# A change to a kernel

A Trainium2 kernel in raw Bass. Each change is traced through the code before it is run; then its result is given, and at the end why.

## The inputs

The reference program's inputs, by name, type and shape:

~~~text
L0_attn_x: float32 [2, 512, 256]
L0_attn_w_project: float32 [768, 256]
L0_attn_w_out: float32 [256, 256]
L0_ffn_router_w: float32 [8, 256]
L0_ffn_shared_gate: float32 [176, 256]
L0_ffn_shared_up: float32 [176, 256]
L0_ffn_shared_down: float32 [256, 176]
L0_ffn_w_gate: float32 [8, 176, 256]
L0_ffn_w_up: float32 [8, 176, 256]
L0_ffn_w_down: float32 [8, 256, 176]
L1_attn_q_kernel: float32 [256, 256]
L1_attn_k_kernel: float32 [256, 64]
L1_attn_v_kernel: float32 [256, 64]
L1_attn_out_kernel: float32 [256, 256]
L1_ffn_gate_w: float32 [8, 256]
L1_ffn_w_gate: float32 [8, 256, 176]
L1_ffn_w_up: float32 [8, 256, 176]
L1_ffn_w_down: float32 [8, 176, 256]
L1_ffn_shgate_w: float32 [256]
L1_ffn_shw_gate: float32 [256, 352]
L1_ffn_shw_up: float32 [256, 352]
L1_ffn_shw_down: float32 [352, 256]
L2_attn_w_aq: float32 [4, 4, 256, 128]
L2_attn_w_ak: float32 [4, 256, 128]
L2_attn_w_av: float32 [4, 256, 128]
L2_attn_w_ao: float32 [4, 4, 128, 256]
L2_ffn_W0: float32 [1024, 256]
L2_ffn_bias0: float32 [1024]
L2_ffn_W1: float32 [256, 1024]
L2_ffn_bias1: float32 [256]
L3_attn_W_K: float32 [16, 128, 256]
L3_attn_W_Q: float32 [16, 128, 256]
L3_attn_W_V: float32 [16, 128, 256]
L3_attn_W_O: float32 [256, 2048]
L3_ffn_W1: float32 [1024, 256]
L3_ffn_b1: float32 [1024]
L3_ffn_W2: float32 [256, 1024]
L3_ffn_b2: float32 [256]
~~~

## The kernel

This version passes the check below. Parts that the changes do not touch are left out, as marked.

~~~python
from contextlib import ExitStack
import numpy as np
import concourse.bass as bass
from concourse import mybir
F32 = mybir.dt.float32
BF16 = mybir.dt.bfloat16
F16 = mybir.dt.float16
ALU = mybir.AluOpType
ACT = mybir.ActivationFunctionType
AX = mybir.AxisListType
P = 128
B = 2
SEQ = 512
TOK = B * SEQ
D = 256
DC = D // P
NT = TOK // P
TPB = SEQ // P
HD = 16
NH = 16
GH = 4
NG = NH // GH
KV1 = 4
DH = 128
KV2 = 4
E = 8
IE = 176
HS0 = 176
HS1 = 352
NF = 1024
LN_EPS = 1e-5
RMS_EPS = 1e-6
MASKED = -1e30
BLK = 6
KQ = BLK * HD
QMAX = 7.0
ROUND = 1.5 * 2 ** 23
N_CONST = 11
def build(nc, W, out):
    ctx = ExitStack()
    with ctx:
        def sb(name, shape, dt=F32):
            return ctx.enter_context(nc.sbuf_tensor(name, shape, dt))
        def sem(name):
            return ctx.enter_context(nc.semaphore(name))
        X = sb("X", [P, NT, D])
        XN = sb("XN", [P, NT, D])
        XNT = sb("XNT", [P, DC, TOK])
# ... lines 49 to 51 left out
        PT = sb("PT", [P, 2, TPB, SEQ])
# ... lines 53 to 78 left out
        PS = [ctx.enter_context(nc.psum_tensor(f"bank{i}", [P, 512], F32)) for i in range(8)]
# ... lines 80 to 82 left out
        S = R2[:, 4096:6144].rearrange("p (m d) -> p m d", m=NT)
# ... lines 84 to 86 left out
        OE = [R2[:, 7168 + 512 * b:7680 + 512 * b] for b in range(2)]
# ... lines 88 to 97 left out
        STK = [ptf[:, 1536 * i:1536 * i + 1536].bitcast(BF16).rearrange("p (h k e) -> p h k e", k=BLK, e=HD)
               for i in range(2)]
        RES = ptf[:, 3072:3584]
# ... lines 101 to 105 left out
        UM = TPB * GH
# ... lines 107 to 110 left out
        MT = [W1[:, 256 * b:256 * b + 256].bitcast(BF16)[0:3 * GH, :] for b in range(B)]
# ... lines 112 to 127 left out
        eu1 = W2[:, DC * H1:2 * DC * H1].rearrange("p (c n) -> p c n", c=DC)
        ed1 = W2[:, 2 * DC * H1:2 * DC * H1 + 14 * D].rearrange("p (m n) -> p m n", m=14)
        wa = W2[:, 0:2048]
        wb = W2[:, 2048:4096]
        rope2 = W2[:, 4096:5120].rearrange("p (s t) -> p s t", s=2)
        tern = W2[:, 5120:7168].bitcast(BF16)
        absw = W2[:, 7168:9216]
        bout = W2[:, 10240:10240 + D]
        ta = tern[:, 0:2048].rearrange("p (c n) -> p c n", c=DC)
        tb = tern[:, 2048:4096].rearrange("p (m n) -> p m n", m=8)
        r1b = R1[:, :].bitcast(BF16)
        xb0 = r1b[:, 0:2048].rearrange("p (c t) -> p c t", c=DC)
        he0 = r1b[:, 2048:2048 + 11 * 512].rearrange("p (m t) -> p m t", m=11)
        hs0 = R1[:, 4096:5120].rearrange("p (m t) -> p m t", m=2)
        act01 = [R1[:, 5120 + 512 * i:5632 + 512 * i] for i in range(2)]
        prod01 = [R1[:, 6144 + 512 * i:6656 + 512 * i] for i in range(2)]
        h1 = R1[:, 7168:7168 + 14 * 512].rearrange("p (m t) -> p m t", m=14)
        fpost = [R1[:, 14336 + 256 * i:14592 + 256 * i] for i in range(2)]
        gpost = [R1[:, 14848 + 256 * i:15104 + 256 * i] for i in range(2)]
        fpost16 = [R1[:, 15360 + 128 * i:15488 + 128 * i].bitcast(F16) for i in range(2)]
        h2 = R1[:, 7168:7168 + 2048].bitcast(F16).rearrange("p (m t) -> p m t", m=8)
        x16 = R2[:, 0:1024].bitcast(F16).rearrange("p (c t) -> p c t", c=DC)
        wparts = W2[:, 4096:10240].bitcast(BF16)
        wap = wparts[:, 0:3 * 2048].rearrange("p (s c n) -> p s c n", s=3, c=DC)
        wbp = wparts[:, 3 * 2048:6 * 2048].rearrange("p (s m n) -> p s m n", s=3, m=8)
        wres = ptf[:, 0:2048]
        xp3 = R2[:, 0:3072].bitcast(BF16).rearrange("p (s c t) -> p s c t", s=3, c=DC)
        h3p = r1b[:, 6144:6144 + 3 * 4096].rearrange("p (s m t) -> p s m t", s=3, m=8)
        h3f = [R1[:, 9216 + 512 * i:9728 + 512 * i] for i in range(4)]
        xres = ptf[:, 0:2048]
        y3 = R1[:, 12288:14336].rearrange("p (m d) -> p m d", m=NT)
        ld = {k: sem(f"loaded_{k}") for k in
              ("x", "identf", "const", "attn0", "ffn0", "ffn0cast", "attn1", "ffn1", "wo2", "wo3", "ffn2", "ffn3", "stored")}
        const_made = sem("const_made")
        var_ready, rstd_ready, xn_ready = sem("var_ready"), sem("rstd_ready"), sem("xn_ready")
        xnt_ps, xnt_ready = sem("xnt_ps"), sem("xnt_ready")
        dve_step, pool_step = sem("dve_step"), sem("pool_step")
        logit_ps, logit_sub, logit_exp, comb_ready, comb_ps, comb_sb = (
            sem(n) for n in ("logit_ps", "logit_sub", "logit_exp", "comb_ready", "comb_ps", "comb_sb"))
        qkv_ps, part1, res1, part2, stk_ready, v_stored = (
            sem(n) for n in ("qkv_ps", "part1", "res1", "part2", "stk_ready", "v_stored"))
        stk_ps, stk_act, stk_dve = sem("stk_ps"), sem("stk_act"), sem("stk_dve")
        part2q = sem("part2q")
        rms_sq, rms_rstd, rot_ready = sem("rms_sq"), sem("rms_rstd"), sem("rot_ready")
        qk_scaled, rot_sin, rot_cos = sem("qk_scaled"), sem("rot_sin"), sem("rot_cos")
        smax_ps, smax_used, nm_step, nm_ready, nm_ps, nm_sb = (
            sem(n) for n in ("smax_ps", "smax_used", "nm_step", "nm_ready", "nm_ps", "nm_sb"))
        nm_row = [sem(f"nm_row_{b}") for b in range(B)]
        coreb = [{k: sem(f"{k}_{l}") for k in
                  ("st_ps", "pb_ready", "pv_ps", "oe_ready", "tk_ps", "otok_done", "vs_ready", "den")} for l in range(2)]
        corea = [{k: sem(f"{k}_{l + 2}") for k in
                  ("s_ps", "nm", "e_ready", "rinv", "p_ready", "pt_ps", "pt_sb", "o_ps", "o_used",
                   "pj_ps", "pj_used", "wqk", "wv", "rope_a", "rope_b", "k_used", "v_used")} for l in range(2)]
        ot_ps, ot_sb, out_ps, s_ready = sem("ot_ps"), sem("ot_sb"), sem("out_ps"), sem("s_ready")
        xb_ready, parts_ready = sem("xb_ready"), sem("parts_ready")
        ffn = [{k: sem(f"{k}_{l}") for k in
                ("gu_ps", "act", "prod", "part2", "h", "y_ps", "f", "g", "mul", "xup")} for l in range(4)]
        abs_max, abs_all, tern_cnt, tern_all, q_max, q_all, fin = (
            sem(n) for n in ("abs_max", "abs_all", "tern_cnt", "tern_all", "q_max", "q_all", "fin"))
        HID0 = [(128 * m, 128) for m in range(11)]
        SH0 = [(0, HS0 // 2), (HS0 // 2, HS0 // 2)]
        HID1 = [(128 * m, min(128, H1 - 128 * m)) for m in range(14)]
        ORDER01 = ((0, 1, 2, 3, 11, 4, 5, 6, 7, 8, 12, 9, 10), tuple(range(14)))
        LN_PAIRS = NT // 2
        STACK_BANK = (2, 0)
        FIRST_BANKS = (3, 7, 4, 5)
        SCORE_BANK, OUT_BANK, TURN_BANK = (0, 1, 2, 5), 4, 6
        KV2_STEPS = {0: ("q", 0), 2: ("k", 0), 4: ("v", 0), 5: ("q", 1), 6: ("k", 1), 7: ("v", 1)}
        KV_STEPS = {1: ("q", 0), 3: ("k", 0), 4: ("v", 0), 5: ("q", 1), 6: ("k", 1), 7: ("v", 1)}
        Q_STEPS = {2: ("q", 0), 6: ("q", 1)}
        TILES = B * TPB
        def head_plan(l):
            hb = 1 if l == 3 else NH // KV2
            kv = KV_STEPS if l == 3 else KV2_STEPS
            plan = [kv if h == hb - 1 else Q_STEPS for h in range(hb)]
            return hb, NH // hb, plan
        block = ctx.enter_context(nc.Block())
        @block.sync
        def _(sp):
            for m in range(NT):
                sp.dma_start(X[:, m, :], W["x"][m]).then_inc(ld["x"], 16)
            n_const = 0
            for t, s in ((identf, "identf"), (identb, "identb"), (mask_qk, "mask_qk"), (mask_kq, "mask_kq"),
                         (sel1, "sel1"), (rw0, "rw0"), (rw1, "rw1"),
                         (rope1, "rope1"), (bias2, "bias2"), (bias3, "bias3"), (desc, "desc")):
                dst = t[tuple(slice(None) for _ in t.shape)]
                sp.dma_start(dst, W[s]).then_inc(ld["identf" if s == "identf" else "const"], 16)
                n_const += 1
                if s == "identf":
                    sp.dma_start(wqkv0, W["wqkv0"]).then_inc(ld["attn0"], 16)
                    sp.dma_start(wo0, W["wo0"]).then_inc(ld["attn0"], 16)
            assert n_const == N_CONST
            for t, s in ((sg0, "sg0"), (su0, "su0"), (sd0, "sd0")):
                sp.dma_start(t, W[s]).then_inc(ld["ffn0"], 16)
            def maxima_rows(g, b):
                sp.wait_ge(nm_sb, g * B + b + 1)
                for h in range(GH):
                    dst = qstk[KQ:KQ + 3, bass.ds(g * GH + h, 1), b * SEQ:(b + 1) * SEQ]
                    sp.dma_start(dst, MT[b][3 * h:3 * h + 3, :].unsqueeze(1)).then_inc(nm_row[b], 16)
            maxima_rows(0, 0)
            with sp.Fori(0, NG - 1) as g:
                maxima_rows(g, 1)
                maxima_rows(g + 1, 0)
            maxima_rows(NG - 1, 1)
            sp.wait_ge(out_ps, NT)
            sp.dma_start(wqkv1, W["wqkv1"]).then_inc(ld["attn1"], 16)
            sp.dma_start(wo1, W["wo1"]).then_inc(ld["attn1"], 16)
            sp.wait_ge(ffn[0]["y_ps"], NT)
            for t, s in ((eg1, "eg1"), (eu1, "eu1"), (ed1, "ed1")):
                sp.dma_start(t, W[s]).then_inc(ld["ffn1"], 16)
            for l in (2, 3):
                ca = corea[l - 2]
                wq, wk, wv = W[f"wq{l}"], W[f"wk{l}"], W[f"wv{l}"]
                hb, iters, plan = head_plan(l)
                sp.wait_ge(out_ps, NT * l)
                sp.dma_start(wqkv23[:, 0], wq[0]).then_inc(ca["wqk"], 16)
                sp.dma_start(wqkv23[:, 1], wk[0]).then_inc(ca["wqk"], 16)
                sp.dma_start(wqkv23[:, 2], wv[0]).then_inc(ca["wv"], 16)
                sp.dma_start(wo23, W[f"wo{l}"]).then_inc(ld[f"wo{l}"], 16)
                sp.wait_ge(ffn[l - 1]["y_ps"], NT)
# ... lines 248 to 253 left out
                sp.dma_start(bout, W[f"bout{l}"]).then_inc(ld[f"ffn{l}"], 16)
                npj = sum(len(x) for x in plan)
                with sp.Fori(0, iters - 1) as i:
                    for h in range(hb):
                        last = h == hb - 1
                        sp.wait_ge(ca["pj_ps"], i * npj + 2 * h + (5 if last and hb == 1 else 6))
                        sp.dma_start(wqkv23[:, 0], wq[i * hb + h + 1]).then_inc(ca["wqk"], 16)
                        if last:
                            sp.dma_start(wqkv23[:, 1], wk[i + 1]).then_inc(ca["wqk"], 16)
                            if hb == 1:
                                sp.wait_ge(ca["pj_ps"], i * npj + 6)
                            sp.dma_start(wqkv23[:, 2], wv[i + 1]).then_inc(ca["wv"], 16)
                for h in range(hb - 1):
                    sp.wait_ge(ca["pj_ps"], (iters - 1) * npj + 2 * h + 6)
                    sp.dma_start(wqkv23[:, 0], wq[NH - hb + h + 1]).then_inc(ca["wqk"], 16)
            for m in range(NT):
                sp.wait_ge(fin, m // 2 + 1)
# ... lines 271 to 273 left out
        def _(pool):
            steps = [0]
            def own(ins):
                steps[0] += 1
                ins.then_inc(pool_step, 1)
                pool.wait_ge(pool_step, steps[0])
            pool.memset(mhalf[:, :], -0.5).then_inc(const_made, 1)
            pool.wait_ge(const_made, 1)
            def ln_rstd(l):
                pool.wait_ge(var_ready, l + 1)
                own(pool.tensor_scalar(rstd[:, :], mv[:, :, 1], LN_EPS, None, ALU.add))
                pool.tensor_tensor(rstd[:, :], rstd[:, :], mhalf[:, 0:NT], ALU.pow).then_inc(rstd_ready, 1)
            def stack_part2(l, m, nq, nk):
                pool.wait_ge(res1, NT * l + m + 1)
                stk = STK[m % 2]
                res = RES[:, 0:(nq + nk) * HD].rearrange("p (h e) -> p h e", e=HD)
                k = res[:, nq:nq + nk].unsqueeze(2).broadcast_to([P, nk, 2, HD])
                pool.tensor_copy(stk[:, nq:nq + nk, 1:5:3, :], k).then_inc(part2, 1)
            def rotate_sin(m):
                pool.wait_ge(qk_scaled, m + 1)
                if m >= 2:
                    pool.wait_ge(rot_ready, m - 1)
                n, hf, v, c = NH + KV1, HD // 2, QK1[:, m, 0:320].rearrange("p (h e) -> p h e", e=HD), rot_c[m % 2]
                sin = rope1[:, 1, m % TPB, :].unsqueeze(1).broadcast_to([P, n, HD])
                pool.tensor_tensor(c[:, :, 0:hf], v[:, :, hf:], sin[:, :, 0:hf], ALU.mult)
                pool.tensor_tensor(c[:, :, hf:], v[:, :, 0:hf], sin[:, :, hf:], ALU.mult).then_inc(rot_sin, 1)
# ... lines 300 to 329 left out
            def rms(b):
                pool.wait_ge(rms_sq, 2 * TPB * (b + 1))
                q, k = small[:, 16 + TPB * b:16 + TPB * (b + 1)], small[:, 24 + TPB * b:24 + TPB * (b + 1)]
                own(pool.tensor_scalar(q, small[:, TPB * b:TPB * (b + 1)], 1.0 / D, RMS_EPS, ALU.mult, ALU.add))
                own(pool.tensor_scalar(k, small[:, 8 + TPB * b:8 + TPB * (b + 1)], 1.0 / (KV1 * HD), RMS_EPS,
                                       ALU.mult, ALU.add))
                qk = small[:, 16:32].rearrange("p (s m) -> p s m", s=2)[:, :, TPB * b:TPB * (b + 1)]
                half = mhalf[:, 0:2 * TPB].rearrange("p (s m) -> p s m", s=2)
                pool.tensor_tensor(qk, qk, half, ALU.pow).then_inc(rms_rstd, 1)
# ... lines 339 to 348 left out
            ca = corea[0]
            hb, iters, plan = head_plan(2)
            def rope_add(n, dst):
                pool.wait_ge(ca["rope_a"], n + 1)
                pool.tensor_tensor(dst, ropet, ropeu, ALU.add).then_inc(ca["pj_used"], 1)
            def rope_body(i, last):
                k = 0
                npj = sum(1 for x in plan for s in x.values() if s[0] != "v")
                for h in range(hb):
                    for u in range(TILES):
                        ev = plan[h].get(u)
                        if ev and ev[0] != "v" and not (last and h == hb - 1):
                            rope_add(i * npj + 4 + k, (qs if ev[0] == "q" else ks)[ev[1]])
                            k += 1
            k = 0
# ... lines 364 to 384 left out
        def _(pe):
            mm, tr = pe.matmul, pe.transpose
            def ln_transpose(l):
                if l == 0:
                    pe.wait_ge(ld["identf"], 16)
                for k in range(LN_PAIRS):
                    pe.wait_ge(xn_ready, NT * l + 2 * k + 2)
                    for m in range(2):
                        for c in range(DC):
                            ins = tr(PS[k][:, (m * DC + c) * P:(m * DC + c + 1) * P],
                                     XN[:, 2 * k + m, c * P:(c + 1) * P], identf[:, :])
                    ins.then_inc(xnt_ps, 1)
            def router(l, rw, n):
                if l == 0:
                    pe.wait_ge(ld["const"], 16 * (N_CONST - 1))
                pe.wait_ge(xnt_ready, LN_PAIRS * (l + 1))
                for m in range(NT):
                    for c in range(DC):
                        ins = mm(PS[7][:, m * 16:m * 16 + n], XNT[:, c, m * P:(m + 1) * P], rw[:, c, :],
                                 start=c == 0, stop=c == DC - 1)
                ins.then_inc(logit_ps, 1)
            def router_transpose(l, n):
                pe.wait_ge(comb_ready, l + 1)
                for m in range(NT):
                    ins = tr(PS[6][:, :].bitcast(BF16)[0:n, m * P:(m + 1) * P], comb[:, m, 0:n], identb[:, :])
                ins.then_inc(comb_ps, 1)
            def stack_transpose(l, m, nh):
                pe.wait_ge(stk_ready, NT * l + m + 1)
                if l == 1 and m == 0:
                    pe.wait_ge(qk_scaled, 3)
                for k in range((nh + 7) // 8):
                    if m >= 1:
                        if k < 2:
                            pe.wait_ge(stk_act, 2 * NT * l + 2 * (m - 1) + k + 1)
                        else:
                            pe.wait_ge(stk_dve, 2 * NT * l + ((nh + 7) // 8 - 2) * (m - 1) + k - 1)
                    for h in range(8 * k, min(nh, 8 * k + 8)):
                        ins = tr(PS[STACK_BANK[l] + k][:, :].bitcast(BF16)[0:KQ, (h % 8) * P:(h % 8 + 1) * P],
                                 STK[m % 2][:, h].rearrange("p k e -> p (k e)"), identb[:, :])
                    ins.then_inc(stk_ps, 1)
            def project01(l):
                nh = NH + (NH if l == 0 else KV1)
                pe.wait_ge(ld[f"attn{l}"], 32)
                if l == 0:
                    for m in range(NT):
                        if m >= 2:
                            pe.wait_ge(res1, m - 1)
                        for c in range(DC):
                            mm(PS[6 * (m % 2)][:, :], XNT[:, c, m * P:(m + 1) * P], wqkv0[:, c, 0:512],
                               start=c == 0, stop=c == DC - 1)
                        if m >= 2:
                            pe.wait_ge(v_stored, m - 1)
                        if m == 1:
                            pe.wait_ge(logit_sub, 1)
                        for c in range(DC):
                            ins = mm(PS[(1, 7)[m % 2]][:, 0:256], XNT[:, c, m * P:(m + 1) * P], wqkv0[:, c, 512:768],
                                     start=c == 0, stop=c == DC - 1)
                        ins.then_inc(qkv_ps, 1)
                        if m >= 1:
                            stack_transpose(0, m - 1, nh)
                    stack_transpose(0, NT - 1, nh)
                else:
                    pe.wait_ge(xnt_ready, 2 * LN_PAIRS)
                    for m in range(NT):
                        for c in range(DC):
                            ins = mm(PS[m][:, 0:384], XNT[:, c, m * P:(m + 1) * P], wqkv1[:, c, :],
                                     start=c == 0, stop=c == DC - 1)
                        ins.then_inc(qkv_ps, 1)
                    for m in range(NT):
                        stack_transpose(1, m, nh)
                        if m == NT - 3:
                            pe.wait_ge(qk_scaled, NT)
                            router(1, rw1, E + 1)
            def stk_copied(l):
                pe.wait_ge(stk_act, 2 * NT * (l + 1))
                pe.wait_ge(stk_dve, 2 * NT + NT * l)
            def max_scores(g, w, tiles, banks=(3, 7)):
                b, h = w // GH, w % GH
                for t in tiles:
                    if len(banks) == 2:
                        pe.wait_ge(smax_used, g * (B * GH * TPB) + w * TPB + t + 1)
                    elif w >= 1:
                        pe.wait_ge(smax_used, w * TPB + t + 1 - 2)
                    n = (t + 1) * P
                    dst = PS[banks[t % len(banks)]]
                    mm(dst[:, 0:n], qstk[0:KQ, g * GH + h, b * SEQ + t * P:b * SEQ + (t + 1) * P],
                       kstk[0:KQ, g * GH + h, b * SEQ:b * SEQ + n], start=True, stop=False)
                    mm(dst[:, t * P:n], identb[:, :], mask_qk[:, :], start=False, stop=True).then_inc(smax_ps, 1)
            def turn_maxima(g, b):
                pe.wait_ge(nm_ready, g * B + b + 1)
                for t in range(TPB):
                    ins = tr(PS[TURN_BANK][:, :].bitcast(BF16)[0:3 * GH, t * P:(t + 1) * P],
                             nm3[b][:, t].rearrange("p h k -> p (h k)"), identb[:, :])
                ins.then_inc(nm_ps, 1)
            def attention01(l):
                cb = coreb[l]
                causal = l == 0
                rows = KQ + 3 if l == 0 else KQ
                stages = B * TPB
                def scores(g, w):
                    b, j = w // TPB % B, w % TPB
                    if causal and j == 0:
                        pe.wait_ge(nm_row[b], 64 * (g + 1 + B))
                    q0 = j * P if causal else 0
                    for h in range(GH):
                        pe.wait_ge(cb["pb_ready"], (g * stages + w) * GH + h + 1)
                        dst = PS[SCORE_BANK[h]]
                        ins = mm(dst[:, q0:SEQ],
                                 kstk[0:rows, g * GH + h if l == 0 else g, b * SEQ + j * P:b * SEQ + (j + 1) * P],
                                 qstk[0:rows, g * GH + h, b * SEQ + q0:(b + 1) * SEQ],
                                 start=True, stop=not causal)
                        if causal:
                            ins = mm(dst[:, q0:q0 + P], identb[:, :], mask_kq[:, :], start=False, stop=True)
                        ins.then_inc(cb["st_ps"], 1)
                def values(g, w):
                    b, j = w // TPB, w % TPB
                    if j == 0:
                        pe.wait_ge(cb["vs_ready"], g * B + b + 1)
                        pe.wait_ge(cb["oe_ready"], g * B + b + 1)
                    pe.wait_ge(cb["pb_ready"], (g * stages + w + 1) * GH + GH)
                    q0 = j * P if causal else 0
                    for h in range(GH):
                        ins = mm(PS[OUT_BANK][32 * h:32 * h + 32, q0:SEQ], vs[b][:, j, h if l == 0 else 0, :],
                                 PT[:, w % 2, h, q0:SEQ], start=j == 0, stop=j == TPB - 1)
                    ins.then_inc(cb["pv_ps"], 1)
                def turn_outputs(g, b, last):
                    unit = g * B + b
                    pe.wait_ge(cb["oe_ready"], unit + 1 + 1)
                    pe.wait_ge(cb["otok_done"], unit + 2)
                    if causal:
                        pe.wait_ge(nm_sb, unit + (1 if last and b == 1 else 2))
                    for t in range(TPB):
                        ins = tr(PS[TURN_BANK][:, t * P:(t + 1) * P], OE[b][:, t * P:(t + 1) * P], identf[:, :])
                    ins.then_inc(cb["tk_ps"], 1)
                def body(g, last):
                    maxima = causal and not last
                    for w in range(stages):
# ... lines 522 to 537 left out
                        if maxima:
                            max_scores(g + 1, w, (2,))
                        values(g, w)
                        if maxima:
                            max_scores(g + 1, w, (3,))
                    turn_outputs(g, 1, last)
                pe.sem_inc(cb["pv_ps"], 2)
                pe.sem_inc(cb["tk_ps"], 2)
                if l == 0:
                    stk_copied(0)
                    pe.sem_inc(nm_ps, 2)
                    for w in range(B * GH):
                        max_scores(0, w, range(TPB), FIRST_BANKS)
                        if w == GH:
                            turn_maxima(0, 0)
                    pe.wait_ge(smax_used, B * GH * TPB + 2)
                    pe.wait_ge(const_made, 3)
                else:
                    stk_copied(1)
                scores(0, 0)
                with pe.Fori(0, NG - 1) as g:
                    body(g, False)
                body(NG - 1, True)
            def turn_heads(l):
                pe.wait_ge(coreb[l]["otok_done"], NG * B + 2)
                for k in range(LN_PAIRS):
                    for m in range(2):
                        for c in range(DC):
                            ins = tr(PS[k][:, (m * DC + c) * P:(m * DC + c + 1) * P],
                                     O_tok[:, 2 * k + m, c * P:(c + 1) * P], identf[:, :])
                    ins.then_inc(ot_ps, 1)
                router_transpose(l, (E, 3 * E + 3)[l])
                pe.wait_ge(ot_sb, LN_PAIRS * (l + 1))
            def out_projection(l, heads, w, n):
                if l >= 2:
                    pe.wait_ge(ld[f"wo{l}"], 16)
                    pe.wait_ge(corea[l - 2]["o_used"], NH * B + 1)
                for m in range(NT):
                    if l < 2 and m == 2:
                        pe.wait_ge(comb_sb, l + 1)
                    if m >= 4:
                        pe.wait_ge(s_ready, NT * l + m - 3)
                    for k in range(n):
                        ins = mm(PS[4 + m % 4][:, 0:D], heads[:, k, m * P:(m + 1) * P], w[:, k, :],
                                 start=k == 0, stop=k == n - 1)
                    ins.then_inc(out_ps, 1)
                pe.wait_ge(s_ready, NT * l + 6)
            def attention23(l):
                ca = corea[l - 2]
                hb, iters, plan = head_plan(l)
                nt = hb * TILES
                npj = sum(len(x) for x in plan)
                nqk = sum(1 for x in plan for s in x.values() if s[0] != "v")
                def project(kind, b, n, wn, ahead=0):
                    bank = PS[6 + n % 2] if ahead else PS[7]
                    pe.wait_ge(ca["wv" if kind == "v" else "wqk"], wn)
                    if ahead == 0 or n >= 1:
                        pe.wait_ge(ca["pj_used"], n + 1 - ahead)
                    if kind == "v":
                        for t in range(TPB):
                            for c in range(DC):
                                ins = mm(bank[:, t * P:(t + 1) * P],
                                         XNT[:, c, b * SEQ + t * P:b * SEQ + (t + 1) * P], wqkv23[:, 2, c, :],
                                         start=c == 0, stop=c == DC - 1)
                    else:
                        for c in range(DC):
                            ins = mm(bank[:, :], wqkv23[:, 0 if kind == "q" else 1, c, :],
                                     XNT[:, c, b * SEQ:(b + 1) * SEQ], start=c == 0, stop=c == DC - 1)
                    ins.then_inc(ca["pj_ps"], 1)
                def scores(n0, u, npjd):
                    b, t = u // TPB % B, u % TPB
                    pe.wait_ge(ca["pj_used"], npjd + 1)
                    pe.wait_ge(ca["e_ready"], n0 + u + 1)
                    n = (t + 1) * P
                    mm(PS[u % 4][:, 0:n], qs[b][:, t * P:n], ks[b][:, 0:n], start=True, stop=False)
                    mm(PS[u % 4][:, t * P:n], identb[:, :], mask_qk[:, :], start=False, stop=True)\
                        .then_inc(ca["s_ps"], 1)
                def turn(n0, u):
                    t = u % TPB
                    pe.wait_ge(ca["p_ready"], n0 + u + 1)
                    pe.wait_ge(ca["pt_sb"], n0 + u + 1)
                    for j in range(t + 1):
                        ins = tr(PS[4 + u % 2][:, j * P:(j + 1) * P], Pr[u % 4][:, j * P:(j + 1) * P], identf[:, :])
                    ins.then_inc(ca["pt_ps"], 1)
                def values(n0, u, unit):
                    b, slot = u // TPB % B, u // TPB % 2
                    pe.wait_ge(ca["pt_sb"], n0 + u + 1 + 2)
                    pe.wait_ge(ca["o_used"], unit + 1)
                    for j in range(TPB):
                        ins = mm(PS[6][:, j * P:SEQ], vv[b][:, j, :], PT[:, slot, j, j * P:SEQ],
                                 start=j == 0, stop=j == TPB - 1)
                    ins.then_inc(ca["o_ps"], 1)
                def body(i, last):
                    k = 0
                    for h in range(hb):
                        for v in range(TILES):
                            u = h * TILES + v
                            turn(i * nt, u)
                            nxt = u + 4
                            if nxt < nt or not last:
                                scores(i * nt, nxt, i * npj + need_of[nxt // TPB])
                            ev = plan[h].get(v)
                            if ev and not (last and h == hb - 1):
                                project(ev[0], ev[1], i * npj + 6 + k, w_of(i, h, ev[0]))
                                k += 1
                            if v % TPB == TPB - 1:
                                pe.wait_ge(ca["pj_used"], i * npj + (4 if u < TPB else 7))
                                values(i * nt, u, i * (hb * B) + u // TPB)
                def w_of(i, h, kind):
                    if kind == "v":
                        return i * 16 + 32
                    if l == 3:
                        return i * 32 + 64
                    return i * 80 + 32 + (16 * (h + 1) if h < hb - 1 else 80)
                need_of = {}
                cnt = 6
                need_of[0] = 2
                need_of[1] = 5
                for h in range(hb):
                    ks_ = sorted(plan[h])
                    for v in ks_:
                        cnt += 1
                        kind, b = plan[h][v]
                        if kind == "q" and plan[h] is Q_STEPS or kind == "k":
                            need_of[(h + 1) * B + b] = cnt
                pe.sem_inc(ca["pt_ps"], 4)
                pe.sem_inc(ca["o_ps"], 2)
                pe.wait_ge(xnt_ready, LN_PAIRS * (l + 1))
                k = 0
                for b in range(B):
                    for kind in "qkv":
                        project(kind, b, k, 16 if kind == "v" else 32, 1)
                        k += 1
                    if b == 0:
                        for u in range(4):
                            scores(0, u, need_of[0])
                with pe.Fori(0, iters - 1) as i:
                    body(i, False)
                body(iters - 1, True)
            def ffn01(l):
                f = ffn[l]
                nm = 13 if l == 0 else 14
                if l == 0:
                    pe.wait_ge(ld["ffn0"], 48)
                    pe.wait_ge(ld["ffn0cast"], 48)
                    pe.wait_ge(xb_ready, 1)
                else:
                    pe.wait_ge(ld["ffn1"], 48)
                pe.wait_ge(comb_sb, l + 1)
                with pe.Fori(0, B) as b:
                    for n, m in enumerate(ORDER01[l]):
                        pe.wait_ge(f["h"], b * nm + n + 1 + (nm % 2 if n == 0 else 0))
                        i = n % 2
                        if l == 0 and m < 11:
                            c0, r = HID0[m]
                            wg, wu, xx = eg0, eu0, xb0
                        elif l == 0:
                            c0, r = SH0[m - 11]
                            wg, wu, xx = sg0, su0, XNT
                        else:
                            c0, r = HID1[m]
                            wg, wu, xx = eg1, eu1, XNT
                        for bank, w in ((i, wg), (2 + i, wu)):
                            for c in range(DC):
                                ins = mm(PS[bank][0:r, :], w[:, c, c0:c0 + r], xx[:, c, bass.ds(b * SEQ, SEQ)],
                                         start=c == 0, stop=c == DC - 1)
                        if l == 1 or m < 11:
                            ne = E if l == 0 else 3 * E + 3
                            ins = mm(PS[4 + i][0:r, :], sel1[0:ne, c0:c0 + r],
                                     combT[0:ne, bass.ds(b * SEQ, SEQ)], start=True, stop=True)
                        ins.then_inc(f["gu_ps"], 1)
                    for t in range(TPB):
                        pe.wait_ge(f["f"], b * TPB + t + 1)
                        for n, m in enumerate(ORDER01[l]):
                            if t == 0:
                                pe.wait_ge(f["h"], b * nm + n + 1 + 2)
                            if l == 0 and m < 11:
                                a, w = he0[:, m, t * P:(t + 1) * P], ed0[:, m, :]
                            elif l == 0:
                                r = SH0[m - 11][1]
                                a, w = hs0[0:r, m - 11, t * P:(t + 1) * P], sd0[0:r, m - 11, :]
                            else:
                                r = HID1[m][1]
# ... lines 721 to 768 left out
        def _(act):
            fn = nc.scalar.activation
            def copy(dst, src):
                return nc.scalar.copy(dst, src)
            def ln_copy(l):
                for k in range(LN_PAIRS):
                    act.wait_ge(xnt_ps, LN_PAIRS * l + k + 1)
                    src = PS[k][:, :].rearrange("p (m c t) -> p c m t", m=2, c=DC)
                    dst = XNT[:, :, 2 * k * P:(2 * k + 2) * P].rearrange("p c (m t) -> p c m t", m=2)
                    copy(dst, src).then_inc(xnt_ready, 1)
            def router_act(l):
                act.wait_ge(logit_sub, l + 1)
                fn(rt[:, 1], rt[:, 0], ACT.Exp).then_inc(logit_exp, 1)
                if l == 1:
                    fn(sgf[:, 0, :], PS[7][:, 0:128].rearrange("p (m e) -> p m e", e=16)[:, :, E],
                       ACT.Sigmoid).then_inc(logit_exp, 1)
            def stack_copy(l, m):
                for k in range(2):
                    nb = 4 if l == 0 else 3
                    act.wait_ge(stk_ps, (4 * NT if l else 0) + nb * m + k + 1)
                    nq = 8 * k
                    dst = qstk[0:KQ, nq:nq + 8, m * P:(m + 1) * P]
                    src = PS[STACK_BANK[l] + k][:, :].bitcast(BF16)[0:KQ, :].rearrange("p (h t) -> p h t", h=8)
                    copy(dst, src).then_inc(stk_act, 1)
            def stack_part1(l, m, src, nq, nk):
                stk = STK[m % 2]
                if m >= 2:
                    nb = 4 if l == 0 else 3
                    act.wait_ge(stk_ps, (4 * NT if l else 0) + nb * (m - 1))
                v = src.rearrange("p (h e) -> p h e", e=HD)
                q = v[:, 0:nq].unsqueeze(2).broadcast_to([P, nq, 3, HD])
                k = v[:, nq:nq + nk].unsqueeze(2).broadcast_to([P, nk, 2, HD])
                copy(stk[:, 0:nq, 0:3, :], q)
                copy(stk[:, nq:nq + nk, 0:4:3, :], k)
                copy(stk[:, nq:nq + nk, 5, :], v[:, nq:nq + nk]).then_inc(part1, 1)
# ... lines 804 to 813 left out
                    def squares(m):
                        act.wait_ge(qkv_ps, NT + m + 1)
                        if m >= 1:
                            act.wait_ge(rms_sq, 2 * m)
                        fn(RT1[:, 0:256], PS[m][:, 0:256], ACT.Square,
                           accum_out=small[:, m:m + 1]).then_inc(rms_sq, 1)
                        fn(RT1[:, 256:320], PS[m][:, 256:320], ACT.Square,
                           accum_out=small[:, 8 + m:9 + m]).then_inc(rms_sq, 1)
                        copy(V_all1[:, m, :, 0:HD],
                             PS[m][:, 320:384].rearrange("p (h e) -> p h e", e=HD)).then_inc(v_stored, 1)
                    def scale(m):
                        act.wait_ge(rms_rstd, m // TPB + 1)
                        nc.scalar.mul(QK1[:, m, 0:256], PS[m][:, 0:256], small[:, 16 + m:17 + m])
                        nc.scalar.mul(QK1[:, m, 256:320], PS[m][:, 256:320], small[:, 24 + m:25 + m])\
                            .then_inc(qk_scaled, 1)
# ... lines 829 to 842 left out
            def comb_copy(l, n):
                act.wait_ge(comb_ps, l + 1)
                copy(combT[0:n, :], PS[6][:, :].bitcast(BF16)[0:n, :]).then_inc(comb_sb, 1)
# ... lines 846 to 849 left out
                def copy_maxima(g, b):
                    act.wait_ge(nm_ps, g * B + b + 1 + 2)
                    act.wait_ge(nm_row[b], 64 * (g + B))
                    copy(MT[b], PS[TURN_BANK][:, :].bitcast(BF16)[0:3 * GH, 0:SEQ]).then_inc(nm_sb, 1)
# ... lines 854 to 872 left out
            def turn_copy(l):
                for k in range(LN_PAIRS):
                    act.wait_ge(ot_ps, LN_PAIRS * l + k + 1)
                    src = PS[k][:, :].rearrange("p (m c t) -> p c m t", m=2, c=DC)
                    dst = OT01[:, :, 2 * k * P:(2 * k + 2) * P].rearrange("p c (m t) -> p c m t", m=2)
                    copy(dst, src).then_inc(ot_sb, 1)
            def out_copy(l):
                for m in range(NT):
                    act.wait_ge(out_ps, NT * l + m + 1)
                    copy(S[:, m, :], PS[4 + m % 4][:, 0:D]).then_inc(s_ready, 1)
            def attention23(l):
                ca = corea[l - 2]
                hb, iters, plan = head_plan(l)
                nt = hb * TILES
                npj = sum(len(x) for x in plan)
                act.sem_inc(ca["e_ready"], 4)
                act.sem_inc(ca["pt_sb"], 2)
                act.sem_inc(ca["o_used"], 1)
                act.sem_inc(ca["pj_used"], 1)
                def exponent(n0, u):
                    act.wait_ge(ca["nm"], n0 + u + 1)
                    act.wait_ge(ca["pt_ps"], n0 + u + 1)
                    n = (u % TPB + 1) * P
                    fn(Pr[u % 4][:, 0:n], PS[u % 4][:, 0:n], ACT.Exp, bias=nm[:, u % 4:u % 4 + 1],
                       accum_out=esum[:, u % 4:u % 4 + 1]).then_inc(ca["e_ready"], 1)
                def store_pt(n0, u, unit):
                    t = u % TPB
                    act.wait_ge(ca["pt_ps"], n0 + u + 1 + 4)
                    if t == 0:
                        act.wait_ge(ca["o_ps"], unit + 1)
                    copy(PT[:, u // TPB % 2, 0:t + 1, t * P:(t + 1) * P],
                         PS[4 + u % 2][:, 0:(t + 1) * P].rearrange("p (j q) -> p j q", q=P))\
                        .then_inc(ca["pt_sb"], 1)
                def store_projection(kind, b, n, bank):
                    if kind == "v" or (kind == "q" and l == 3):
                        act.wait_ge(ca["pj_ps"], n + 1)
                        act.wait_ge(ca["pj_used"], n + 1)
                        if kind == "v":
                            copy(vv[b].rearrange("p j e -> p (j e)"), bank[:, :]).then_inc(ca["pj_used"], 1)
                        else:
                            nc.scalar.mul(qs[b], bank[:, :], DH ** -0.5).then_inc(ca["pj_used"], 1)
                def store_output(head, b, unit):
                    act.wait_ge(ca["o_ps"], unit + 1 + 2)
                    copy(OT23[:, head, b * SEQ:(b + 1) * SEQ], PS[6][:, :]).then_inc(ca["o_used"], 1)
                def body(i, first, last):
                    k = -1 if KV_STEPS[TILES - 1] and not first else 0
                    for h in range(hb):
                        for v in range(TILES):
# ... lines 921 to 923 left out
                            if v % TPB == 0 and not (first and u == 0):
                                head = i * hb + h if v else i * hb + h - 1
                                store_output(head, (v // TPB + 1) % B, i * (hb * B) + u // TPB - 1)
                            ev = plan[h].get(v - 1) if v else plan[h - 1].get(TILES - 1)
                            if ev and not (first and u == 0) and not (last and h == hb - 1 and v):
                                store_projection(ev[0], ev[1], i * npj + 6 + k, PS[7])
                                k += 1
                            store_pt(i * nt, u, i * (hb * B) + u // TPB)
# ... lines 932 to 1006 left out
        def _(dve):
            tt, ts, stt, cp = dve.tensor_tensor, dve.tensor_scalar, dve.scalar_tensor_tensor, dve.tensor_copy
            steps = [0]
            def own(ins):
                steps[0] += 1
                ins.then_inc(dve_step, 1)
                dve.wait_ge(dve_step, steps[0])
# ... lines 1014 to 1027 left out
            def over_e(x):
                return x.unsqueeze(2).broadcast_to([P, NT, E])
            def router(l):
                dve.wait_ge(logit_ps, l + 1)
                if l == 0:
                    dve.wait_ge(ld["const"], 16 * (N_CONST - 1))
                logits = PS[7][:, 0:128].rearrange("p (m e) -> p m e", e=16)[:, :, 0:E]
                own(dve.tensor_reduce(rs[:, 0, :], logits, AX.X, ALU.max))
                tt(rt[:, 0], logits, over_e(rs[:, 0, :]), ALU.subtract).then_inc(logit_sub, 1)
            def probabilities(l):
                dve.wait_ge(logit_exp, 1 if l == 0 else 3)
                own(dve.tensor_reduce(rs[:, 1, :], rt[:, 1], AX.X, ALU.add))
                own(dve.reciprocal(rs[:, 2, :], rs[:, 1, :]))
                own(tt(rt[:, 2], rt[:, 1], over_e(rs[:, 2, :]), ALU.mult))
# ... lines 1042 to 1087 left out
            def stack_copy(l, m):
                nb = 4 if l == 0 else 3
                for k in range(2, nb):
                    dve.wait_ge(stk_ps, (4 * NT if l else 0) + nb * m + k + 1)
                    h0, n = 8 * (k - 2), 8 if l == 0 else KV1
                    cp(kstk[0:KQ, h0:h0 + n, m * P:(m + 1) * P],
                       PS[STACK_BANK[l] + k][:, :].bitcast(BF16)[0:KQ, 0:n * P].rearrange("p (h t) -> p h t", h=n))\
                        .then_inc(stk_dve, 1)
            def rotate(m):
                dve.wait_ge(qk_scaled, m + 1)
                v = QK1[:, m, 0:320].rearrange("p (h e) -> p h e", e=HD)
                cos = rope1[:, 0, m % TPB, :].unsqueeze(1).broadcast_to([P, NH + KV1, HD])
                tt(rot_a[m % 2], v, cos, ALU.mult).then_inc(rot_cos, 1)
                dve.wait_ge(rot_cos, m + 1)
                dve.wait_ge(rot_sin, m + 1)
                tt(v, rot_a[m % 2], rot_c[m % 2], ALU.add).then_inc(rot_ready, 1)
# ... lines 1104 to 1119 left out
            def row_maxima(g, w, tiles, banks=(3, 7)):
                b, h = w // GH, w % GH
                for t in tiles:
                    dve.wait_ge(smax_ps, g * (B * GH * TPB) + w * TPB + t + 1)
                    dve.tensor_reduce(nmx[b][:, t, h:h + 1], PS[banks[t % len(banks)]][:, 0:(t + 1) * P], AX.X, ALU.max,
                                      negate=True).then_inc(smax_used, 1)
# ... lines 1126 to 1135 left out
                tt(nm3[b][:, :, :, 2], nmr, nm3[b][:, :, :, 1], ALU.subtract).then_inc(nm_ready, 1)
            def attention01(l):
                cb = coreb[l]
                causal = l == 0
                dve.sem_inc(cb["oe_ready"], 1)
                dve.sem_inc(cb["otok_done"], 2)
                def normalise(g, b):
                    dve.wait_ge(cb["tk_ps"], g * B + b + 1 + 2)
                    tk = PS[TURN_BANK][:, :].rearrange("p (t h e) -> p t h e", t=TPB, e=32)
                    dve.reciprocal(den[:, :, :], tk[:, :, :, HD]).then_inc(cb["den"], 1)
                    dve.wait_ge(cb["den"], g * B + b + 1)
                    tt(O_tok[:, b * TPB:(b + 1) * TPB, bass.ds(g * (GH * HD), GH * HD)]
                       .rearrange("p t (h e) -> p t h e", e=HD),
                       tk[:, :, :, 0:HD], den[:, :, :].unsqueeze(3).broadcast_to([P, TPB, GH, HD]),
                       ALU.mult).then_inc(cb["otok_done"], 1)
                def body(g, last):
                    maxima = causal and not last
                    for w in range(B * GH):
                        if maxima:
                            row_maxima(g + 1, w, (0, 1))
                        if w == GH:
                            normalise(g, 0)
                        if maxima:
                            row_maxima(g + 1, w, (2, 3))
                        if w % TPB == TPB - 1:
                            b = w // TPB
                            dve.wait_ge(cb["pv_ps"], g * (B * TPB) + w + 1 + 2)
                            dve.wait_ge(cb["tk_ps"], g * B + b + 1)
                            cp(OE[b], PS[OUT_BANK][:, :]).then_inc(cb["oe_ready"], 1)
                        if maxima and w % GH == GH - 1:
                            maxima_parts(g + 1, w // GH)
                        if last and w == 0:
                            probabilities(l)
                        elif last and w in (1, 2):
                            largest(w - 1)
                        elif last and w == 4:
                            combine_weights(l)
                    normalise(g, 1)
                if causal:
                    dve.sem_inc(smax_used, 2)
                    for w in range(B * GH):
                        row_maxima(0, w, range(TPB), FIRST_BANKS)
                        if w % GH == GH - 1:
                            maxima_parts(0, w // GH)
                with dve.Fori(0, NG - 1) as g:
                    body(g, False)
                body(NG - 1, True)
            def attention23(l):
                ca = corea[l - 2]
                hb, iters, plan = head_plan(l)
                nt = hb * TILES
                npj = sum(len(x) for x in plan)
                nqk = sum(1 for x in plan for s in x.values() if s[0] != "v")
                if l == 2:
                    dve.wait_ge(ld["ffn2"], 64)
                def maximum(n0, u):
                    dve.wait_ge(ca["s_ps"], n0 + u + 1)
                    dve.tensor_reduce(nm[:, u % 4:u % 4 + 1], PS[u % 4][:, 0:(u % TPB + 1) * P], AX.X, ALU.max,
                                      negate=True).then_inc(ca["nm"], 1)
                def normalise(n0, u):
                    dve.wait_ge(ca["e_ready"], n0 + u + 1 + 4)
                    c = u % 4
                    dve.reciprocal(erec[:, c:c + 1], esum[:, c:c + 1]).then_inc(ca["rinv"], 1)
                    dve.wait_ge(ca["rinv"], n0 + u + 1)
                    p = Pr[c][:, 0:(u % TPB + 1) * P]
                    ts(p, p, erec[:, c:c + 1], None, ALU.mult).then_inc(ca["p_ready"], 1)
                def store_projection(kind, b, n, bank):
                    if l == 3 and kind == "k":
                        dve.wait_ge(ca["pj_ps"], n + 1)
                        dve.wait_ge(ca["pj_used"], n + 1)
                        cp(ks[b], bank[:, :]).then_inc(ca["pj_used"], 1)
                    elif l == 2 and kind != "v":
                        dve.wait_ge(ca["pj_ps"], n + 1)
                        dve.wait_ge(ca["pj_used"], n + 1)
                        x, hf = bank, DH // 2
                        tt(ropet, x[:, :], rope2[:, 0, :], ALU.mult)
                        tt(ropeu[0:hf, :], x[hf:, :], rope2[hf:, 1, :], ALU.mult)
                        tt(ropeu[hf:, :], x[0:hf, :], rope2[0:hf, 1, :], ALU.mult).then_inc(ca["rope_a"], 1)
                def body(i, last):
                    k = 0
                    for h in range(hb):
                        for v in range(TILES):
                            u = h * TILES + v
                            if u + 2 < nt or not last:
                                normalise(i * nt, u + 2)
                            if u + 4 < nt or not last:
                                maximum(i * nt, u + 4)
                            ev = plan[h].get(v)
                            if ev and not (last and h == hb - 1):
                                store_projection(ev[0], ev[1], i * npj + 6 + k, PS[7])
                                k += 1
                k = 0
                for b in range(B):
                    for kind in "qkv":
                        store_projection(kind, b, k, PS[6 + k % 2])
                        k += 1
                    if b == 0:
                        for u in range(4):
                            maximum(0, u)
                normalise(0, 0)
                normalise(0, 1)
                with dve.Fori(0, iters - 1) as i:
                    body(i, False)
                body(iters - 1, True)
            def ffn01(l):
# ... lines 1241 to 1262 left out
                    def update(t):
                        dve.wait_ge(f["g" if l == 0 else "f"], b * TPB + t + 1 + (0 if l == 0 else 2))
                        tile = (b * TPB + t)
                        tt(gpost[t % 2], gpost[t % 2], S[:, tile, :], ALU.mult).then_inc(f["mul"], 1)
                        dve.wait_ge(f["mul"], b * TPB + t + 1)
                        tt(X[:, tile, :], X[:, tile, :], gpost[t % 2], ALU.add).then_inc(f["xup"], 1)
# ... lines 1269 to 1306 left out
                        def third(m):
                            dve.wait_ge(f["part2"], b * 8 + m + 1)
                            tt(h3p[:, 2, m, :], h3f[m % 4], h3p[:, 1, m, :], ALU.subtract).then_inc(f["h"], 1)
# ... lines 1310 to 1317 left out
                    def update(t):
                        tile = b * TPB + t
                        dve.wait_ge(f["g"], tile + 1)
                        tt(gpost[t % 2], gpost[t % 2], S[:, tile, :], ALU.mult).then_inc(f["mul"], 1)
                        dve.wait_ge(f["mul"], tile + 1)
                        tt(X[:, tile, :], X[:, tile, :], gpost[t % 2], ALU.add).then_inc(f["xup"], 1)
# ... lines 1324 to 1363 left out
                def gate(k, m):
                    dve.wait_ge(f["g"], k + 1)
                    own(tt(y3[:, m, :], y3[:, m, :], S[:, m, :], ALU.mult))
                    tt(X[:, m, :], X[:, m, :], y3[:, m, :], ALU.add).then_inc(fin, 1)
# ... lines 1368 to 1395 left out
def tile_k(w):
    w = np.asarray(w)
    return np.ascontiguousarray(w.reshape(-1, P, w.shape[-1]).transpose(1, 0, 2))
def flat(w):
    return np.ascontiguousarray(w.reshape(w.shape[0], -1))
def shape_tables():
# ... lines 1402 to 1424 left out
    t["desc"] = np.tile((E - np.arange(E)).astype(np.float32), (P, 1))
    return t
def kernel(**inputs):
# ... lines 1428 to 1450 left out
    def heads(w):
        w = w.reshape(-1, DC, P, DH)
        return np.ascontiguousarray(w.transpose(0, 2, 1, 3))
# ... lines 1454 to 1465 left out
    w = {k: nc.dram_tensor(f"in_{k}", v.shape, mybir.dt.from_np(v.dtype), kind="ExternalInput").ap() for k, v in a.items()}
    out = nc.dram_tensor("out", (NT, P, D), F32, kind="ExternalOutput").ap()
# ... lines 1468 to 1471 left out
~~~

## The check

Each version is built for the chip and then run in the instruction-level simulator with its race detector on. The run must end, and the outputs must be finite and agree with the reference within bounds. A version can fail by a data race, a semaphore race, a deadlock, NaN or inf, wrong values, a read of memory that it has not written, or a refusal by the build. The simulator fills memory that was never written with NaN and refuses most reads of bytes that still belong to an earlier tile.

## Change 1, to the kernel above

~~~diff
--- before.py
+++ after.py
@@ -177,7 +177,7 @@
                   ("st_ps", "pb_ready", "pv_ps", "oe_ready", "tk_ps", "otok_done", "vs_ready", "den")} for l in range(2)]
         corea = [{k: sem(f"{k}_{l + 2}") for k in
                   ("s_ps", "nm", "e_ready", "rinv", "p_ready", "pt_ps", "pt_sb", "o_ps", "o_used",
-                   "pj_ps", "pj_used", "wqk", "wv", "rope_a", "rope_b", "k_used", "v_used")} for l in range(2)]
+                   "pj_ps", "pj_used", "wqk", "wv", "rope_a")} for l in range(2)]
         ot_ps, ot_sb, out_ps, s_ready = sem("ot_ps"), sem("ot_sb"), sem("out_ps"), sem("s_ready")
         xb_ready, parts_ready = sem("xb_ready"), sem("parts_ready")
         ffn = [{k: sem(f"{k}_{l}") for k in
@@ -192,7 +192,7 @@
         STACK_BANK = (2, 0)
         FIRST_BANKS = (3, 7, 4, 5)
         SCORE_BANK, OUT_BANK, TURN_BANK = (0, 1, 2, 5), 4, 6
-        KV2_STEPS = {0: ("q", 0), 2: ("k", 0), 4: ("v", 0), 5: ("q", 1), 6: ("k", 1), 7: ("v", 1)}
+        KV2_STEPS = {0: ("q", 0), 2: ("k", 0), 3: ("q", 1), 5: ("k", 1), 6: ("v", 0), 7: ("v", 1)}
         KV_STEPS = {1: ("q", 0), 3: ("k", 0), 4: ("v", 0), 5: ("q", 1), 6: ("k", 1), 7: ("v", 1)}
         Q_STEPS = {2: ("q", 0), 6: ("q", 1)}
         TILES = B * TPB
@@ -444,8 +444,8 @@
                             stack_transpose(0, m - 1, nh)
                     stack_transpose(0, NT - 1, nh)
                 else:
-                    pe.wait_ge(xnt_ready, 2 * LN_PAIRS)
                     for m in range(NT):
+                        pe.wait_ge(xnt_ready, LN_PAIRS + m // 2 + 1)
                         for c in range(DC):
                             ins = mm(PS[m][:, 0:384], XNT[:, c, m * P:(m + 1) * P], wqkv1[:, c, :],
                                      start=c == 0, stop=c == DC - 1)
@@ -587,7 +587,6 @@
                 hb, iters, plan = head_plan(l)
                 nt = hb * TILES
                 npj = sum(len(x) for x in plan)
-                nqk = sum(1 for x in plan for s in x.values() if s[0] != "v")
                 def project(kind, b, n, wn, ahead=0):
                     bank = PS[6 + n % 2] if ahead else PS[7]
                     pe.wait_ge(ca["wv" if kind == "v" else "wqk"], wn)
@@ -641,7 +640,7 @@
                                 project(ev[0], ev[1], i * npj + 6 + k, w_of(i, h, ev[0]))
                                 k += 1
                             if v % TPB == TPB - 1:
-                                pe.wait_ge(ca["pj_used"], i * npj + (4 if u < TPB else 7))
+                                pe.wait_ge(ca["pj_used"], i * npj + (v0_stored if u < TPB else 7))
                                 values(i * nt, u, i * (hb * B) + u // TPB)
                 def w_of(i, h, kind):
                     if kind == "v":
@@ -649,6 +648,7 @@
                     if l == 3:
                         return i * 32 + 64
                     return i * 80 + 32 + (16 * (h + 1) if h < hb - 1 else 80)
+                v0_stored = 2 + [plan[hb - 1][v] for v in sorted(plan[hb - 1])].index(("v", 0))
                 need_of = {}
                 cnt = 6
                 need_of[0] = 2
@@ -662,9 +662,9 @@
                             need_of[(h + 1) * B + b] = cnt
                 pe.sem_inc(ca["pt_ps"], 4)
                 pe.sem_inc(ca["o_ps"], 2)
-                pe.wait_ge(xnt_ready, LN_PAIRS * (l + 1))
                 k = 0
                 for b in range(B):
+                    pe.wait_ge(xnt_ready, LN_PAIRS * l + LN_PAIRS // B * (b + 1))
                     for kind in "qkv":
                         project(kind, b, k, 16 if kind == "v" else 32, 1)
                         k += 1
@@ -1185,7 +1185,6 @@
                 hb, iters, plan = head_plan(l)
                 nt = hb * TILES
                 npj = sum(len(x) for x in plan)
-                nqk = sum(1 for x in plan for s in x.values() if s[0] != "v")
                 if l == 2:
                     dve.wait_ge(ld["ffn2"], 64)
                 def maximum(n0, u):
~~~

### Trace

1. Hunks in order.
   - (a) `corea` loses `rope_b`, `k_used` and `v_used`.
   - (b) `KV2_STEPS` becomes q0@0, k0@2, q1@3, k1@5, v0@6, v1@7. It serves layer 2 only (PSUM bank 7; `qs`, `ks`, `vv`; `pj_ps`, `pj_used`).
   - (c) `project01(1)` replaces one wait `xnt_ready >= 2 * LN_PAIRS` by a per-tile wait `LN_PAIRS + m // 2 + 1`. It reads `XNT` and writes `PS[m]`, m = 0..7.
   - (d) `nqk` goes from PE `attention23`.
   - (e) The wait before `values` uses `v0_stored`, defined after `w_of`.
   - (f) PE `attention23` splits its `xnt_ready` wait into one per batch.
   - (g) `nqk` goes from DVE `attention23`.

2. Hunks (a), (d), (g). Both `attention23` bodies that lose `nqk` are printed whole and do not use it. No printed line names `rope_b`, `k_used` or `v_used`. Pool lines 364 to 384 and ACT lines 932 to 1006 are left out, so nothing is claimed about them. No fault is visible.

3. Hunk (b), counts. For layer 2, hb = 4, iters = 4 and npj = 6 + 6 = 12. The prologue order is q0,k0,v0,q1,k1,v1 (n = 0..5). The body's last six of trip i are n = 12i+12 to 12i+17: q0,k0,q1,k1,v0,v1. PE, DVE, Pool and ACT all walk `plan` by ascending step. ACT consumes one step late through `plan[h].get(v - 1)`, with `k = -1` on trips after the first, so v1 of the previous trip is n = 12i+5 in both counts. Pool's 10 q/k adds per trip keep the order in which DVE raises `rope_a`. Numbers agree.

4. Does the earlier q1 overwrite `qs[1]` while scores need it? In head 3, `scores` for tiles 4..7 of that head go out at steps 0..3. At step 3 `scores(i * nt, nxt, ...)` precedes `project`. The Trainium skill's tensor page has matmuls complete in program order, so `pj_ps` from q1 implies those scores are finished; DVE waits on it and Pool writes after `rope_a`. Closed. k1 at step 5 is later still. v0 at step 6 follows `values` of step 3. v1's `pj_ps` can precede `values` of step 7, but ACT runs `store_output`, waiting on `o_ps`, before storing v1 at the next v = 0. Closed.

5. Hunk (b), the derived waits. `need_of[8]` = 14 covers q0 and k0, still right. `need_of[1]` = 5 in trip i >= 1 demands 12i+5 projections, which includes k1 (the 4th) and v0. Could waiting on v0 block PE at step 0 of the next trip? `project` of v1 at step 7 already waits `pj_used >= n + 1`, hence for v0. ACT stores v0 at its step 7, and PE's `turn` and `scores` of step 7 come before that project. This has the same one-step spacing as v0@4, q1@5 before, although ACT lines 921 to 923 are left out. No cycle is visible.

6. Hunk (e). For layer 2 `v0_stored` = 2 + 4 = 6; `pj_used` starts with one extra, so five projections are stored: v0 is third in trip 0 and fifth afterwards. For layer 3 the index is 2, giving 4 as before. Both correct. SP reloads `wqkv23[:, 0]` at 12i+6, after all six, and q1 is within them. Closed.

7. Hunk (c), the `XNT` side. ACT's `ln_copy(1)` raises `xnt_ready` to 4 + k + 1 after filling tiles 2k and 2k+1. PE waits 5 for m = 0,1; 6 for m = 2,3; 7 for m = 4,5; 8 for m = 6,7. Each tile's `XNT` columns are written before they are read. That side closes.

8. Hunk (c), the bank side. Does the target bank still hold something? `ln_transpose` writes `PS[k]` for pair k = 0..3, and `ln_copy` reads `PS[k][:, :]`. Project then writes `PS[m][:, 0:384]`:
   - m = 0: bank 0, copied when the value is 5; the wait is 5. Safe.
   - m = 1: bank 1, copied when the value is 6; the wait is 5. Not safe.
   - m = 2: bank 2, needs 7; the wait is 6. Not safe.
   - m = 3: bank 3, needs 8; the wait is 6. Not safe.
   - m = 4..7: banks 4..7, not used by these transposes.

   The old wait for 8 covered both the data and the banks.

9. Is there another line that holds PE back? `pe.wait_ge(ld["attn1"], 32)` is about weights. PE's own transposes precede the project in its queue, as they must feed `XNT`, but that orders only PE's writes, not ACT's reads. Between m = 0 and m = 1 there is only the `xnt_ready` wait, already met at 5. The caller's lines 721 to 768 are left out. A wait there for 8 would be needed to hide this; the order of calls is not guessed further. On the printed lines, once ACT's copy of bank 0 completes, PE runs two matmuls for m = 0 and then writes bank 1 while ACT copies bank 1. The Trainium skill's PSUM page says the hardware neither arbitrates nor stalls such a TensorE write against a ScalarE read of one bank and quadrant. Nothing orders them, so bytes 0 to 1535 per partition of pair 1's transposes can also be lost before ACT reads them.

10. Hunk (f). For b = 0 the wait is 4l + 2, so `XNT` for tokens 0..511 is ready. The prologue projections use banks 6 and 7, outside 0..3. Then `scores(0, u)` for u = 2,3 writes banks 2 and 3, where pairs 2 and 3 may be uncopied. Its waits are `e_ready >= u + 1` and `pj_used >= 3`. ACT raises both by `act.sem_inc` in its `attention23`, presumably after its `ln_copy`; the calls are left out. A sequencer increment is no completion signal for an earlier engine instruction, by the skill's PSUM page, so an in-flight last copy from bank 3 is weakly guarded. This is a possible second race, narrower than step 8.

11. Weighing. The schedule change in `KV2_STEPS` holds up with its derived counts. The layer-1 projection is reached before layer 2's attention, and its per-tile wait counts `XNT` readiness while forgetting that banks 1..3 are shared with the transposes. PE writing `PS[1]` against ACT reading `PS[1]` is unordered on every schedule. Wrong values would follow, but the race detector should report the unordered accesses first. Forecast: a data race on PSUM banks 1..3 in `project01(1)`.

Verdict before the run: it fails with a data race (chance of passing: 4 in 100).

### Result

The version failed with a data race.

~~~text
PsumBankConflict: PSUM bank conflict (core 0): Activation READ(bank1) and the earlier PE WRITE(bank1) both use PSUM bank 1, partitions 0-31, and nothing orders them: the earlier instruction is PE instruction #1314 and engine Activation is only synchronized with PE instructions through #1302.
Prior Instruction I-2592 :  PE Matmult out=[dt.float32@bank1_set:[[512, 128], [1, 384]]] in=[dt.float32@W1_set+384:[[4864, 128], [1, 384]], dt.float32@XNT_set+1152:[[2048, 128], [1, 128]]] start_tensor_calc=False stop_tensor_calc=True tile_size=(128, 128) tile_position=(0, 0)  update:S[qkv_ps]++1
Current Instruction I-6075 : ACT TensorCopy wait:S[xnt_ps]>=6 out=[dt.float32@XNT_set+256:[[2048, 128], [1024, 2], [1, 256]]] in=[dt.float32@bank1_set:[[512, 128], [128, 2], [256, 2], [1, 128]]]  update:S[xnt_ready]++1
~~~

## Trying a fix

Steps 8 and 9 found it: PE #1314 (`XNT_set+1152`, m = 1, c = 1) writes bank 1, unordered with ACT's pair-1 copy (`xnt_ps>=6`). Each project needs its own bank's copy. Step 10's `scores(0, u)` repeats the slip for banks 2 and 3, so both waits must count banks.

~~~diff
--- before.py
+++ after.py
@@ -446,5 +446,5 @@
                 else:
                     for m in range(NT):
-                        pe.wait_ge(xnt_ready, LN_PAIRS + m // 2 + 1)
+                        pe.wait_ge(xnt_ready, LN_PAIRS + min(m, LN_PAIRS - 1) + 1)
                         for c in range(DC):
                             ins = mm(PS[m][:, 0:384], XNT[:, c, m * P:(m + 1) * P], wqkv1[:, c, :],
@@ -671,4 +671,5 @@
                     if b == 0:
                         for u in range(4):
+                            pe.wait_ge(xnt_ready, LN_PAIRS * l + u + 1)
                             scores(0, u, need_of[0])
                 with pe.Fori(0, iters - 1) as i:
~~~

In layer 1 the waits become 5, 6, 7, 8 and then 8, so banks 0 to 3 are copied before they are written, and `m // 2 + 1` is never undercut. Before layers 2 and 3, score tile u waits for pair u's copy. ACT reaches these counts from PE transposes already queued, so no cycle appears. What remains is a fault of the new `KV2_STEPS` order hidden in left-out lines; its printed counts agree. Chance of passing: 90 in 100.

The patched version passed the check.

The run confirms the repair in the simulator; the patched version was not run on a chip. It cures the race and keeps waits below the old 8 for m = 0 to 2; from m = 3 on the count is 8 again. That "no cycle appears" rests on callers that are left out; the run ended without a deadlock. "Each project needs its own bank's copy" holds only for m = 0 to 3. "Repeats the slip" was never shown: in layer 3 q0's ACT store already counts. No run tested that second wait alone.

## Why change 1 failed

The deciding rule comes from the code: a count that proves a tile's `XNT` columns ready does not by itself free the bank that the tile writes. A bank may be overwritten only when the write is ordered after the copy that reads it. Before the change, `pe.wait_ge(xnt_ready, 2 * LN_PAIRS)` stood ahead of the loop and supplied both orders at once. Such a collision is not arbitrated (step 9), so a chip is exposed to error 1004 or wrong data (not run).

The trace in hindsight. The forecast was right, and by the real cause. Step 8 decided it, and its counts hold.

The result settles what step 9 left open about a hidden wait in the left-out caller: no such wait ordered the pair. The patched version keeps the `KV2_STEPS`, `v0_stored` and removed-semaphore edits, which supports steps 2 to 6 in the simulator only.

Step 10's second race, scores into banks 2 and 3, is not shown by any run: the message names only bank 1. Step 10 says that ACT raises both waits by `act.sem_inc`, but for `pj_used` that gives only one of the three counts needed. The other two come from the stores of q0 and k0, and in layer 3 the store of q0 is itself an ACT instruction (`nc.scalar.mul`). In layer 2 neither store is ACT's, so the doubt stays open there; it rests partly on left-out ACT calls ("presumably after its `ln_copy`") and on `act.sem_inc` behaving as a sequencer increment. The patched version settles it for both layers: score tile u waits for the copy of pair u, while the split waits before the projections stay.

To carry over. When a wait on copied-out data is split into per-tile waits, check for each tile both that its input is ready and that the last read of the memory it overwrites, here a PSUM bank, is done; here tile m, for m = 0 to 3, reads pair m // 2 but overwrites the bank of pair m.
